# adaLN transformer block: attention with reciprocal-cubic weights and gated feed-forward

A Trainium2 kernel in raw Bass, and a series of changes to it. Each change is traced through the code, then its result is given.

Five instruction queues each run the same schedule of steps `s` from -16 to 159, sixteen steps to a block `b`, so that attention for one block overlaps the projections of the next and the feed-forward of the earlier ones. PE forms scores in `Z`, row maxima inputs in `SA` (some of the first ones in `Z`), the value products in `OP` and, the gate products apart, the other products of the steps, listed per block in `MISC`, mostly in `MB`. ScalarE squares, takes reciprocal roots and empties most banks; VectorE forms the cubic and the maxima; Pool squares the cubic, normalises, and prepares `woG`, `W2G`, `xb` and `x1k`; SP moves data to and from DRAM. For each product in `MISC`, `s_made` counts its completion and `s_taken` its evacuation, and PE writes `MB` again only after the `s_taken` count of the `MISC` product before in it. The residual enters through identity matmuls, `xb` into the `x1` product and `x1k` into the `y` product.

## The inputs

The reference program's inputs, by name, type and shape:

~~~text
L0_attn_x: float32 [8, 512, 128]
L0_attn_w_qkv: float32 [384, 128]
L0_attn_w_out: float32 [128, 128]
L0_attn_b_out: float32 [128]
L0_ffn_k0: bool [256, 512]
L0_ffn_k1: bool [512, 512]
L0_ffn_k2: bool [512, 128]
L0_ffn_s0: float32 []
L0_ffn_s1: float32 []
L0_ffn_s2: float32 []
L0_c: float32 [8, 128]
L0_wmod: float32 [128, 768]
~~~

## The kernel

This version passes the check below. Parts that the changes do not touch are left out, as marked.

~~~python
from contextlib import ExitStack
import numpy as np
import concourse.bass as bass
from concourse import mybir
F32 = mybir.dt.float32
F32R = mybir.dt.float32r
U8 = mybir.dt.uint8
ALU = mybir.AluOpType
ACT = mybir.ActivationFunctionType
RSQRT = ACT.Abs_reciprocal_sqrt
AX_X = mybir.AxisListType.X
P = 128
B = 8
S = 512
D = 128
H = 16
HD = D // H
QUAD = 4
NQ = H // QUAD
TB = S // P
HALF = 2 * S
F = 512
KC = F // P
PARTS = 2
EPS = 1e-5
SCALE = HD ** -0.5
C_HI = -1634.0 / 1024.0
C_LO = -3091.0 / 2.0 ** 23
ROOT = 1.0 + C_HI + C_LO
SQ_SHIFT = -1.5 * ROOT
CUB_ADD = 3.0 + 0.75 * ROOT * ROOT
R_PROD = 4 * HD
R_MAX = R_PROD
R_CON = R_MAX + 2
ROWS = 64
PLACES_Q = ((0, 2), (1, 3))
PLACES_K = ((0, 1), (2, 3))
FIRST_UNITS = 12
GROUPS = B * H
RING = 4
AHEAD = 7
BEHIND = 2
AV_BEHIND = 5
LOADS = 4
M_DMAS = 8
FIRST = -1
CHUNKS = 4
assert CHUNKS == KC == TB
MAIN = [
# ... lines 50 to 60 left out
MISC = {b: MAIN for b in range(B - 1)}
# ... lines 62 to 73 left out
]
MISC[B] = [
    ("l1_1", -2, [(0, "c", 2), (1, "d", 2)]), ("l1_2", -2, [(4, "d", 4)]), ("l1_3", -2, [(5, "c", 4)]),
    ("x1", -1, [(8, "a", 4)]), ("y", -2, [(8, "c", 4)]), ("h2T", -1, [(11, "c", 4)]),
    ("l0_0", -1, [(12, "a", 4)]), ("l0_1", -1, [(12, "c", 4)]),
    ("l0_2", -1, [(13, "a", 4)]), ("l0_3", -1, [(13, "c", 4)]),
    ("l1_0", -1, [(14, "a", 2), (14, "c", 2)]), ("l1_1", -1, [(15, "a", 2), (15, "c", 2)]),
]
MISC[B + 1] = [
    ("l1_2", -2, [(0, "a", 2), (0, "c", 2)]), ("l1_3", -2, [(1, "a", 2), (1, "c", 2)]),
    ("y", -2, [(2, "a", 4)]),
]
MAIN_AT = {"xbg": 6, "wog": 5, "den_sq": 6, "den_inv": 7, "att": 7, "st2": 9, "mv2": 10, "rs2": 11, "x1n": 11,
           "w2g": 8, "st1": 6, "mv1": 7, "rs1": 9, "xn": 10}
AT = {b: MAIN_AT for b in range(FIRST, B)}
AT[B - 1] = MAIN_AT | {"w2g": 4, "st2": 8, "mv2": 8, "rs2": 9, "x1n": 9}
AT[B] = MAIN_AT | {"w2g": 2, "st2": 8, "mv2": 8, "rs2": 9, "x1n": 9}
AT[B + 1] = MAIN_AT | {"w2g": 0}
TAIL = ("att", "x1n")
def live(beta):
    return 0 <= beta < B
def group(m):
    i = m % QUAD
    return m // H, m % H // QUAD, i % 2, i // 2 * 2
def logits_at(m, u):
    i = m % QUAD
    return m // H, m % H // QUAD, i // 2, i % 2 * 2 + u
def adaln_block(nc, x, w_qkv, w_out, b_out, k0, k1, k2, s0, s1, s2, c, wmod, out):
    x_t = x.rearrange("b (t p) d -> p (b t) d", p=P)
    parts_q = nc.dram_tensor("parts_q", (NQ, 2, HD, 4, 2, S), F32, kind="Internal").ap()
    parts_k = nc.dram_tensor("parts_k", (NQ, 2, HD, 4, 2, S), F32, kind="Internal").ap()
    gate_rows = nc.dram_tensor("gate_rows", (B, 3 * D), F32, kind="Internal").ap()
    out_t = out.rearrange("b (t p) d -> p (b t) d", p=P)
    with ExitStack() as ctx:
        def sb(name, shape, dt=F32):
            return ctx.enter_context(nc.sbuf_tensor(name, shape, dt))
        def sem(name):
            return ctx.enter_context(nc.semaphore(name))
        Z = ctx.enter_context(nc.psum_tensor("Z", [P, 2, HALF], F32))
        SA = ctx.enter_context(nc.psum_tensor("SA", [P, 2, S], F32))
        OP = ctx.enter_context(nc.psum_tensor("OP", [P, S], F32))
        MB = ctx.enter_context(nc.psum_tensor("MB", [P, S], F32))
        QH = sb("QH", [P, 2 * NQ, S], F32R)
        KH = sb("KH", [P, 2 * NQ, S], F32R)
        QL = sb("QL", [P, 2 * NQ, S], F32R)
# ... lines 119 to 123 left out
        SQ = sb("SQ", [P, PARTS, S], F32R)
        SK = sb("SK", [P, PARTS, S], F32R)
# ... lines 126 to 128 left out
        OT = sb("OT", [P, 2, S])
# ... lines 130 to 143 left out
        hid = [sb("hid0", [P, KC, S]), sb("hid1", [P, KC, S])]
        y = sb("y", [P, TB, D])
        wq = sb("wq", [P, D])
        wk = sb("wk", [P, D])
        wv = sb("wv", [P, D])
        wo = sb("wo", [P, D])
        W0 = sb("W0", [P, F])
        W1 = sb("W1", [P, KC, F])
        W2 = sb("W2", [P, KC, D])
        ident = sb("ident", [P, P])
        mod = sb("mod", [P, 4, B])
        sv = sb("sv", [P, 3])
        st1 = sb("st1", [P, TB, 6])
        mv1 = sb("mv1", [P, TB, 2])
        rs1 = sb("rs1", [P, TB])
        st2 = sb("st2", [P, TB, 6])
        mv2 = sb("mv2", [P, TB, 2])
        rs2 = sb("rs2", [P, TB])
        nm1 = sb("nm1", [P, TB])
        nm2 = sb("nm2", [P, TB])
        shift = sb("shift", [P, 1])
        eps4 = sb("eps4", [P, TB])
        half4 = sb("half4", [P, TB])
        stage = prob[:, 0, :]
        w_rows = stage[:, 0:4 * D].rearrange("p (k d) -> p k d", k=4)
# ... lines 169 to 218 left out
        s_pv = sem("s_pv")
        s_a = sem("s_a")
        s_mx = sem("s_mx")
        s_mh = sem("s_mh")
        s_ml = sem("s_ml")
        s_mp = sem("s_mp")
        s_con = sem("s_con")
        s_rows = sem("s_rows")
        s_mrow = [sem(f"s_mrow{g}") for g in range(NQ)]
        s_qk = [sem(f"s_qk{g}") for g in range(NQ)]
        s_qh = [sem(f"s_qh{g}") for g in range(NQ)]
        s_ot = sem("s_ot")
        s_gat = [sem(f"s_gat{g}") for g in range(2)]
        s_vq = sem("s_vq")
        s_one = sem("s_one")
        s_kone = sem("s_kone")
        s_made = {m[0]: sem("made_" + m[0]) for m in MAIN}
        s_taken = {m[0]: sem("taken_" + m[0]) for m in MAIN}
        s_xa = sem("s_xa")
        s_xb = sem("s_xb")
        s_st1 = sem("s_st1")
        s_mv1 = sem("s_mv1")
        s_rs1 = sem("s_rs1")
        s_ve1 = sem("s_ve1")
        s_ve2 = sem("s_ve2")
# ... lines 244 to 255 left out
        def need(eng, s, n):
            if n > 0:
                eng.wait_ge(s, n)
        order = [(b, i) for b in range(FIRST, B + 2) for i, m in enumerate(MISC[b]) if live(b + m[1])]
        late = [(b, i) for b, i in order if b >= B]
        banks = [MB[:, :], SA[:, 0, :], SA[:, 1, :]]
        def bank_of(b, i):
            if b == FIRST and MISC[b][i][0] == "k":
                return SA[:, 0, :], None
            if (b, i) in late:
                k = late.index((b, i))
                if 0 < k < len(banks):
                    return banks[k], None
                if k:
                    return banks[k % len(banks)], late[k - len(banks)]
            at = order.index((b, i)) - 1
            if at >= 0 and order[at][0] == FIRST and MISC[FIRST][order[at][1]][0] == "k":
                at -= 1
            return MB[:, :], order[at] if at >= 0 else None
        def unit_bank(m, u):
            k = 2 * m + u
            return Z[:, k % 3 - 1, :].rearrange("p (e s) -> p e s", e=2) if k < FIRST_UNITS and k % 3 else SA
        def unit_before(m, u):
            k = 2 * m + u
            return k - 2 if k <= FIRST_UNITS else k
        def steps(body):
            for s in range(FIRST * H, (B + 2) * H):
                body(s)
        def at(s, name, beta_off, b, n):
            return AT[b][name] == n and live(b + beta_off)
        block = ctx.enter_context(nc.Block())
        def write_parts(eng, name, beta):
            src, dst, places = (SQ, parts_q, PLACES_Q) if name == "q" else (SK, parts_k, PLACES_K)
            for a in range(PARTS):
                if a == 0:
                    eng.wait_ge(s_hi, 2 * beta + "qk".index(name) + 1)
                elif beta == 0:
                    eng.wait_ge(s_taken[name], 1)
                else:
                    eng.wait_ge(s_lo, 2 * (beta - 1) + "qk".index(name) + 1)
                for place in places[a]:
                    to = dst[:, :, :, place].rearrange("g e d r s -> (g e d) r s")
                    eng.dma_start(to, src[:, a, :].bitcast(F32)).then_inc(s_parts[name], 16)
        def read_parts(eng, to, of, g, s_done):
            for e in range(2):
                eng.dma_start(to[ROWS * e:ROWS * e + R_PROD, 2 * g:2 * g + 2, :].bitcast(F32),
                              of[g, e].rearrange("d c r s -> (d c) (r s)")).then_inc(s_done[g], 16)
        def pe_setup(pe):
            pe.wait_ge(s_id, 2)
            pe.wait_ge(s_silu, 3)
            nc.tensor.transpose(MB[:, 0:B], c_sil, ident[0:B, 0:B]).then_inc(s_csT, 1)
            pe.wait_ge(ld_w, 3 * 16)
            for i in range(4):
                mm = nc.tensor.transpose(SA[:, 0, i * D:(i + 1) * D], w_rows[:, i, :], ident[:, :])
            mm.then_inc(s_wT, 1)
            pe.wait_ge(s_csil, 1)
            for n, i in enumerate((0, 1, 3, 4)):
                mm = nc.tensor.matmul(MB[:, 64 + n * B:64 + (n + 1) * B], wm[:, i * D:(i + 1) * D], csil,
                                 start=True, stop=True)
            mm.then_inc(s_modp, 1)
            pe.wait_ge(s_mod, 1)
            pe.wait_ge(s_wcp, 1)
        def pe_gates(pe):
            for n, i in enumerate((2, 5)):
                mm = nc.tensor.matmul(SA[0:B, 1, n * D:(n + 1) * D], csil, wm[:, i * D:(i + 1) * D],
                                      start=True, stop=True)
            mm.then_inc(s_gatep, 1)
        def misc_product(pe, b, i, chunks):
            name, off = MISC[b][i][:2]
# ... lines 325 to 327 left out
            if first and prev:
                pb, pi = prev
                pe.wait_ge(s_taken[MISC[pb][pi][0]], pb + MISC[pb][pi][1] + 1)
            elif first and (b, i) in late:
                pe.wait_ge(s_mp, NQ * B)
            bank4 = bank.rearrange("p (t d) -> p t d", t=TB)
            if name == "hT":
                pe.wait_ge(s_xn, beta + 1)
                for t in range(TB):
                    mm = nc.tensor.transpose(bank4[:, t, :], xn[:, t, :], ident[:, :])
            elif name in "qk":
                pe.wait_ge(s_taken["hT"], beta + 1)
                mm = nc.tensor.matmul(bank, (wq if name == "q" else wk)[:, :], hT[:, :], start=True, stop=True)
            elif name == "v":
                for t in range(TB):
                    mm = nc.tensor.matmul(bank4[:, t, :], hT[:, t * P:(t + 1) * P], wv[:, :], start=True, stop=True)
            elif name == "x1":
                pe.wait_ge(s_att, beta + 1)
                pe.wait_ge(s_wog, beta + 1)
                pe.wait_ge(s_xbg, beta + 1)
                for t in range(TB):
                    nc.tensor.matmul(bank4[:, t, :], num[:, t * P:(t + 1) * P], woG[:, :], start=True, stop=False)
                    mm = nc.tensor.matmul(bank4[:, t, :], ident[:, :], xb[:, t, :], start=False, stop=True)
            elif name == "h2T":
                pe.wait_ge(s_x1n, beta + 1)
                for t in range(TB):
                    mm = nc.tensor.transpose(bank4[:, t, :], x1n[:, t, :], ident[:, :])
            elif name[:2] == "l0":
                pe.wait_ge(s_taken["h2T"], beta + 1)
                if beta == 0:
                    pe.wait_ge(s_wts, 2)
                    pe.wait_ge(s_W0, 2)
                m = int(name[3])
                mm = nc.tensor.matmul(bank, W0[:, m * P:(m + 1) * P], h2T[:, :], start=True, stop=True)
            elif name[:2] == "l1":
                if first:
                    for m in range(KC):
                        pe.wait_ge(s_taken[f"l0_{m}"], beta + 1)
                m = int(name[3])
                for kc in chunks:
                    mm = nc.tensor.matmul(bank, W1[:, kc, m * P:(m + 1) * P], hid[0][:, kc, :],
                                          start=(kc == 0), stop=(kc == KC - 1))
            elif name == "y":
                if first:
                    pe.wait_ge(s_w2g, beta + 1)
                    pe.wait_ge(s_x1k, beta + 1)
                    for m in range(KC):
                        pe.wait_ge(s_taken[f"l1_{m}"], beta + 1)
                for t in chunks:
                    for kc in range(KC):
                        nc.tensor.matmul(bank4[:, t, :], hid[1][:, kc, t * P:(t + 1) * P], W2G[:, kc, :],
                                         start=(kc == 0), stop=False)
                    mm = nc.tensor.matmul(bank4[:, t, :], ident[:, :], x1k[:, t, :], start=False, stop=True)
            if last:
                mm.then_inc(s_made[name], 1)
        def pe_step(pe, s):
            b, n = s // H, s % H
            def misc(place):
                for i, (_, off, pieces) in enumerate(MISC[b]):
                    done = 0
                    for step, where, count in pieces:
                        if (step, where) == (n, place) and live(b + off):
                            misc_product(pe, b, i, range(done, done + count))
                        done += count
            def scores(m, h):
# ... lines 393 to 405 left out
                for e in range(2):
                    rows = slice(ROWS * e, ROWS * (e + 1))
                    mm = nc.tensor.matmul(Z[:, h, e * S:(e + 1) * S], KH[rows, 2 * g + r, keys], QH[rows, 2 * g + r, :],
                                          start=True, stop=True)
                mm.then_inc(s_z, 1)
            def logits(m, u):
                if not 0 <= m < GROUPS:
# ... lines 413 to 419 left out
                for e in range(2):
                    rows = slice(ROWS * e, ROWS * (e + 1))
                    mm = nc.tensor.matmul(unit_bank(m, u)[:, e, :], QL[rows, 2 * g + r, qt * P:(qt + 1) * P],
                                          KH[rows, 2 * g + r, :], start=True, stop=True)
                mm.then_inc(s_a, 1)
            def with_v(s):
                quad, tb = (s - AV_BEHIND) // QUAD, (s - AV_BEHIND) % QUAD
# ... lines 427 to 434 left out
                for j in range(QUAD):
                    hh = QUAD * g + j
                    slot = prob[:, tb // 2 * 2 + j // 2, :].rearrange("p (h e q) -> p h e q", h=2, e=2)
                    mm = nc.tensor.matmul(OP[32 * j:32 * j + 2 * HD, :], Vq[:, tb, hh, :, :].rearrange("p d a -> p (d a)"),
                                          slot[:, tb % 2, j % 2, :],
                                          start=(tb == 0), stop=(tb == TB - 1), skip_group_check=True)
                mm.then_inc(s_pv, 1)
            m = s + AHEAD
            scores(s + 1, 0)
# ... lines 444 to 453 left out
        def _(pe):
            pe_setup(pe)
            steps(lambda s: pe_step(pe, s))
        def act_setup(act):
            nc.scalar.preload_act_table_set("natural_log_exp_and_others")
            act.wait_ge(ld_c, 16)
            nc.scalar.activation(c_exp, c_rows, ACT.Exp, scale=-1.0).then_inc(s_cexp, 1)
            nc.scalar.preload_act_table_set("abs_reciprocal_sqrt_and_small")
            act.wait_ge(s_shift, 1)
            act.wait_ge(s_mod, 3)
        def act_step(act, s):
            b, n = s // H, s % H
            def square_of(m, h):
                if 0 <= m < GROUPS:
                    i = 2 * m + h
                    act.wait_ge(s_z, i + 1)
                    need(act, s_cv, i - 1)
                    nc.scalar.activation(sq[:, h, :], Z[:, h, :], ACT.Square, bias=shift[:, 0:1]).then_inc(s_sq, 1)
            def prob_of(m):
                if 0 <= m < GROUPS:
                    act.wait_ge(s_fp, m + 1)
                    if m == 0:
                        act.wait_ge(s_wts, 2)
                        act.wait_ge(s_W0, 2)
                        act.wait_ge(s_gw, 16)
                    if m >= RING:
                        act.wait_ge(s_pv, QUAD * ((m - RING) // QUAD) + 2 * (m % QUAD // 2 + 1))
                    nc.scalar.activation(prob[:, m % RING, :], cub[:, m % RING].rearrange("p a n -> p (a n)"), RSQRT)\
                        .then_inc(s_p, 1)
            def take(place):
                for i, (name, off, pieces) in enumerate(MISC[b]):
                    beta = b + off
                    if pieces[-1][:2] == (n, place) and live(beta):
                        bank = bank_of(b, i)[0]
                        act.wait_ge(s_made[name], beta + 1)
                        if name == "hT":
                            need(act, s_made["v"], beta)
                            nc.scalar.activation(hT[:, :], bank, ACT.Identity, scale=mod[:, 1, beta:beta + 1],
                                                 bias=mod[:, 0, beta:beta + 1]).then_inc(s_taken["hT"], 1)
                        elif name in "qk":
                            dst = SQ if name == "q" else SK
                            need(act, s_parts[name], beta * 4 * 16)
                            scale = SCALE if name == "q" else 1.0
                            if beta == 0:
                                nc.scalar.activation(dst[:, 0, :], bank, ACT.Copy, scale=scale).then_inc(s_hi, 1)
                            else:
                                nc.scalar.activation(dst[:, 1, :].bitcast(F32), bank, ACT.Copy, scale=scale)\
                                    .then_inc(s_taken[name], 1)
                        elif name == "x1":
                            need(act, s_x1k, beta)
                            need(act, s_x1n, beta)
                            nc.scalar.activation(x1[:, :, :].rearrange("p t d -> p (t d)"), bank, ACT.Copy)\
                                .then_inc(s_taken["x1"], 1)
                        elif name == "y":
                            need(act, s_out, 16 * beta)
                            nc.scalar.activation(y[:, :, :].rearrange("p t d -> p (t d)"), bank, ACT.Copy)\
                                .then_inc(s_taken["y"], 1)
                        elif name == "v":
                            need(act, s_vq, NQ * beta)
                            nc.scalar.activation(Vn[:, :, :, :].rearrange("p t h d -> p (t h d)"), bank, ACT.Copy)\
                                .then_inc(s_taken["v"], 1)
                        elif name == "h2T":
                            need(act, s_made["l0_3"], beta)
                            nc.scalar.activation(h2T[:, :], bank, ACT.Identity, scale=mod[:, 3, beta:beta + 1],
                                                 bias=mod[:, 2, beta:beta + 1]).then_inc(s_taken["h2T"], 1)
                        else:
                            layer, j = int(name[1]), int(name[3])
                            if j == 0:
                                need(act, s_made["y" if layer else "l1_3"], beta)
                            nc.scalar.activation(hid[layer][:, j, :], bank, ACT.Relu, scale=sv[:, layer:layer + 1])\
                                .then_inc(s_taken[name], 1)
            def take_numerators(s):
                quad, tb = (s - AV_BEHIND) // QUAD, (s - AV_BEHIND) % QUAD
                if 0 <= quad < B * NQ and tb == TB - 1:
                    act.wait_ge(s_pv, QUAD * (quad + 1))
                    need(act, s_gat[quad % 2], quad // 2 * QUAD * 16)
                    nc.scalar.activation(OT[:, quad % 2, :], OP[:, :], ACT.Copy).then_inc(s_ot, 1)
            square_of(s + 1, 0)
            take("a")
            if at(s, "den_inv", -1, b, n):
                act.wait_ge(s_dsq, b)
                nc.scalar.activation(den, den, RSQRT).then_inc(s_dinv, 1)
            square_of(s + 1, 1)
            take("c")
            take_numerators(s)
            if at(s, "den_sq", -1, b, n):
                for g in range(2):
                    act.wait_ge(s_gat[g], b * (NQ // 2) * QUAD * 16)
                nc.scalar.activation(den, den, ACT.Square).then_inc(s_dsq, 1)
            prob_of(s - BEHIND)
            take("d")
            if b == FIRST and n == 1:
                write_parts(nc.scalar, "k", 0)
                act.wait_ge(s_kone, 1)
                act.wait_ge(s_parts["k"], 4 * 16)
                read_parts(nc.scalar, KH, parts_k, 0, s_qk)
        @block.scalar
        def _(act):
            act_setup(act)
            steps(lambda s: act_step(act, s))
        def dve_setup(dve):
# ... lines 555 to 565 left out
            dve.wait_ge(s_cexp, 1)
            nc.vector.tensor_scalar(c_exp, c_exp, 1.0, None, ALU.add).then_inc(s_silu, 1)
            dve.wait_ge(s_silu, 1)
            nc.vector.reciprocal(c_inv, c_exp).then_inc(s_silu, 1)
# ... lines 570 to 593 left out
        def dve_gates(dve):
            dve.wait_ge(s_gatep, 1)
            nc.vector.tensor_copy(g_in, SA[0:B, 1, 0:2 * D]).then_inc(s_gate, 1)
            dve.wait_ge(s_gate, 1)
            nc.vector.tensor_scalar(g_sign, g_in, 0.0, 2.0, ALU.is_ge, ALU.mult)
            nc.vector.tensor_scalar(g_abs, g_in, -1.0, None, ALU.mult).then_inc(s_gate, 1)
            dve.wait_ge(s_gate, 2)
            nc.vector.tensor_tensor(g_abs, g_abs, g_in, ALU.max).then_inc(s_gate, 1)
            dve.wait_ge(s_gate, 3)
            nc.vector.tensor_scalar(g_abs, g_abs, 0.25, None, ALU.max)
            nc.vector.tensor_scalar(g_sign, g_sign, -1.0, None, ALU.add).then_inc(s_gate, 1)
            dve.wait_ge(s_gate, 4)
            nc.vector.tensor_tensor(g_sign, g_sign, g_abs, ALU.mult).then_inc(s_gate, 1)
            dve.wait_ge(s_gate, 5)
            dve.wait_ge(ld_s, 4 * 16)
            nc.vector.tensor_scalar(g_row[:, 0:D], g_sign[:, 0:D], 1.0, None, ALU.mult)
            nc.vector.tensor_tensor(g_row[:, D:2 * D], g_sign[:, 0:D], bo8, ALU.mult)
            nc.vector.tensor_scalar(g_row[:, 2 * D:3 * D], g_sign[:, D:2 * D], sv[0:B, 2:3], None, ALU.mult)\
                .then_inc(s_gate, 1)
            nc.vector.tensor_scalar(sv[:, 0:2], sv[:, 0:2], 2.0, None, ALU.mult).then_inc(s_sv, 1)
            nc.vector.memset(OP[:, :], 0.0)
            dve.wait_ge(s_sv, 1)
            dve.wait_ge(ld_k, 3 * 16)
            nc.vector.tensor_tensor(W0[:, :], k0u[:, 0, :], k0u[:, 1, :], ALU.subtract).then_inc(s_W0, 1)
            dve.wait_ge(s_W0, 1)
            nc.vector.tensor_scalar(W0[:, :], W0[:, :], 2.0, None, ALU.mult).then_inc(s_W0, 1)
        def dve_step(dve, s):
            b, n = s // H, s % H
            def cubic(m, h):
                if 0 <= m < GROUPS:
                    dve.wait_ge(s_sq, 2 * m + h + 1)
                    need(dve, s_p, m + 1 - RING)
                    if m == 0 and h == 0:
                        dve.wait_ge(s_rows, 2 * 16)
                    nc.vector.scalar_tensor_tensor(cub[:, m % RING, h, :], sq[:, h, :], CUB_ADD, Z[:, h, :],
                                                   ALU.add, ALU.mult).then_inc(s_cv, 1)
            def maxima(m, u):
                if not 0 <= m < GROUPS:
                    return
                _, _, r, qt = logits_at(m, u)
                dve.wait_ge(s_a, 2 * m + u + 1)
                to = mx[:, m // QUAD % 2, :].rearrange("p (e c) -> p e c", e=2)[:, :, TB * r + qt]
                nc.vector.tensor_reduce(to, unit_bank(m, u)[:, :, :], AX_X, ALU.max).then_inc(s_mx, 1)
            def of_maxima(m, stage):
                if not (0 < m <= GROUPS and m % QUAD == 0):
                    return
                quad = m // QUAD - 1
                i = quad % 2
                raw = mx[:, i, :].rearrange("p (e c) -> p e c", e=2)
                if stage == 0:
                    dve.wait_ge(s_mx, 2 * m)
                    nc.vector.tensor_scalar(ms[:, i, :, 0, :], raw, -1.0, None, ALU.mult).then_inc(s_mh, 1)
                elif stage == 1:
                    dve.wait_ge(s_mh, quad + 1)
                    nc.vector.scalar_tensor_tensor(ms[:, i, :, 1, :], raw, -1.0, ms[:, i, :, 0, :].bitcast(F32),
                                                   ALU.mult, ALU.subtract).then_inc(s_ml, 1)
                else:
                    dve.wait_ge(s_ml, quad + 1)
                    if quad >= 2:
                        dve.wait_ge(s_mrow[(quad - 2) % NQ], ((quad - 2) // NQ + 1) * M_DMAS * 16)
                    nc.vector.transpose(mp[:, i, :], ms[:, i].rearrange("p e a c -> p (e a c)").bitcast(F32))\
                        .then_inc(s_mp, 1)
            def split(b, n):
                for i, (name, off, pieces) in enumerate(MISC[b]):
                    if name in "qk" and b + off == 0 and pieces[-1][0] + 1 == n:
                        src = SQ if name == "q" else SK
                        dve.wait_ge(s_hi, "qk".index(name) + 1)
                        nc.vector.scalar_tensor_tensor(src[:, 1, :], bank_of(b, i)[0], SCALE if name == "q" else 1.0,
                                                       src[:, 0, :].bitcast(F32), ALU.mult, ALU.subtract)\
                            .then_inc(s_taken[name], 1)
            def misc():
                if at(s, "st1", 2, b, n):
                    dve.wait_ge(s_xa, 16 * (b + 3))
                    for t in range(TB):
                        bn = nc.vector.bn_stats(st1[:, t, :], xa[:, t, :])
                    bn.then_inc(s_st1, 1)
                if at(s, "mv1", 2, b, n):
                    dve.wait_ge(s_st1, b + 3)
                    need(dve, s_xn, b + 2)
                    for t in range(TB):
                        bn = nc.vector.bn_aggr(mv1[:, t, :], st1[:, t, :])
                    bn.then_inc(s_mv1, 1)
                if at(s, "st2", -1, b, n):
                    dve.wait_ge(s_taken["x1"], b)
                    for t in range(TB):
                        bn = nc.vector.bn_stats(st2[:, t, :], x1[:, t, :])
                    bn.then_inc(s_st2, 1)
                if at(s, "mv2", -1, b, n):
                    dve.wait_ge(s_st2, b)
                    need(dve, s_x1n, b - 1)
                    for t in range(TB):
                        bn = nc.vector.bn_aggr(mv2[:, t, :], st2[:, t, :])
                    bn.then_inc(s_mv2, 1)
                if b == B and at(s, "att", -1, b, n):
                    dve.wait_ge(s_dinv, b)
                    nc.vector.tensor_tensor(num, num, den, ALU.mult).then_inc(s_att, 1)
                if b == B and at(s, "x1n", -1, b, n):
                    dve.wait_ge(s_rs2, b)
                    need(dve, s_made["h2T"], b - 1)
                    for t in range(TB):
                        last = nc.vector.tensor_scalar(x1n[:, t, :], x1[:, t, :], mv2[:, t, 0:1], rs2[:, t:t + 1],
                                                       ALU.subtract, ALU.mult)
                    last.then_inc(s_x1n, 1)
            m = s + AHEAD
            cubic(s, 0)
            of_maxima(m, 0)
            maxima(m, 0)
            of_maxima(m, 1)
            split(b, n)
            cubic(s, 1)
            of_maxima(m, 2)
            maxima(m, 1)
            misc()
            if b == FIRST and n == 3:
                dve_gates(dve)
        @block.vector
        def _(dve):
            dve_setup(dve)
            steps(lambda s: dve_step(dve, s))
        def root_of(pool, beta, mv, rs, s_ve, s_done):
            nc.gpsimd.tensor_tensor(rs[:, :], mv[:, :, 1], eps4[:, :], ALU.add).then_inc(s_ve, 1)
            pool.wait_ge(s_ve, beta + 1)
            nc.gpsimd.tensor_tensor(rs[:, :], rs[:, :], half4[:, :], ALU.pow).then_inc(s_done, 1)
        def pool_setup(pool):
            nc.gpsimd.memset(ident[:, :], 0.0).then_inc(s_id, 1)
            pool.wait_ge(s_id, 1)
            nc.gpsimd.affine_select(out=ident[:, :], in_=ident[:, :], compare_op=ALU.not_equal, fill=1.0, base=0,
# ... lines 721 to 728 left out
            pool.wait_ge(ld_k, 3 * 16)
            nc.gpsimd.tensor_scalar(W1[:, :, :], k1u, 2.0, -1.0, ALU.mult, ALU.add).then_inc(s_wts, 1)
            nc.gpsimd.tensor_scalar(W2[:, :, :], k2u, 2.0, -1.0, ALU.mult, ALU.add).then_inc(s_wts, 1)
            nc.gpsimd.memset(QL[:, :, :].bitcast(F32), 0.0).then_inc(s_one, 1)
            nc.gpsimd.memset(QH[:, :, :].bitcast(F32), 0.0).then_inc(s_one, 1)
        def pool_step(pool, s):
            b, n = s // H, s % H
            def square_of(m):
                if 0 <= m < GROUPS:
                    pool.wait_ge(s_cv, 2 * (m + 1))
                    ff = cub[:, m % RING].rearrange("p a n -> p (a n)")
                    nc.gpsimd.tensor_tensor(ff, ff, ff, ALU.mult).then_inc(s_fp, 1)
            def normalise(beta, k, src, mv, rs, nm, dst, s_rs, s_free, s_nm, s_done):
                pool.wait_ge(s_rs, beta + 1)
                nc.gpsimd.tensor_tensor(nm[:, :], mv[:, :, 0], rs[:, :], ALU.mult).then_inc(s_nm, 1)
                pool.wait_ge(s_nm, 2 * k + 1)
                nc.gpsimd.tensor_scalar(nm[:, :], nm[:, :], -1.0, 0.0, ALU.mult, ALU.add).then_inc(s_nm, 1)
                pool.wait_ge(s_nm, 2 * k + 2)
                need(pool, s_free, beta)
                for t in range(TB):
                    last = nc.gpsimd.tensor_scalar(dst[:, t, :], src[:, t, :], rs[:, t:t + 1], nm[:, t:t + 1],
                                                   ALU.mult, ALU.add)
                last.then_inc(s_done, 1)
            def parts_of(beta, name):
                if beta >= B:
                    return
                src = SQ if name == "q" else SK
                i = 2 * beta + "qk".index(name)
                pool.wait_ge(s_taken[name], beta + 1)
                nc.gpsimd.tensor_scalar(src[:, 0, :], src[:, 1, :].bitcast(F32), 1.0, 0.0, ALU.mult, ALU.add)\
                    .then_inc(s_hi, 1)
                pool.wait_ge(s_hi, i + 1)
                nc.gpsimd.tensor_tensor(src[:, 1, :], src[:, 1, :].bitcast(F32), src[:, 0, :].bitcast(F32), ALU.subtract)\
                    .then_inc(s_lo, 1)
            def v_in(beta, g):
                if live(beta):
                    i = NQ * beta + g
                    pool.wait_ge(s_taken["v"], beta + 1)
                    need(pool, s_pv, QUAD * (i + 1 - NQ))
                    hs = slice(QUAD * g, QUAD * (g + 1))
                    nc.gpsimd.tensor_copy(Vq[:, :, hs, :, 0], Vn[:, :, hs, :]).then_inc(s_vq, 1)
            if n == 0 and live(b - 2):
                pool.wait_ge(s_taken["x1"], b - 1)
                need(pool, s_taken["y"], b - 2)
                nc.gpsimd.tensor_scalar(x1k[:, :, :], x1[:, :, :], 1.0, 0.0, ALU.mult, ALU.add).then_inc(s_x1k, 1)
            if n in (1, 2) and 0 <= b < B:
                parts_of(b + 1, "qk"[n - 1])
# ... lines 776 to 779 left out
            if at(s, "wog", -1, b, n):
                pool.wait_ge(s_gA, 16 * b)
                need(pool, s_made["x1"], b - 1)
                nc.gpsimd.tensor_tensor(woG[:, :], wo[:, :], gA[:, 0:D], ALU.mult).then_inc(s_wog, 1)
            if at(s, "xbg", -1, b, n):
                pool.wait_ge(s_gA, 16 * b)
                pool.wait_ge(s_xb, 16 * b)
                for t in range(TB):
                    tt = nc.gpsimd.tensor_tensor(xb[:, t, :], xb[:, t, :], gA[:, D:2 * D], ALU.add)
                tt.then_inc(s_xbg, 1)
            if b < B and at(s, "att", -1, b, n):
                pool.wait_ge(s_dinv, b)
                nc.gpsimd.tensor_tensor(num, num, den, ALU.mult).then_inc(s_att, 1)
            if at(s, "w2g", -2, b, n):
                pool.wait_ge(s_gB, 16 * (b - 1))
                need(pool, s_made["y"], b - 2)
                for kc in range(KC):
                    tt = nc.gpsimd.tensor_tensor(W2G[:, kc, :], W2[:, kc, :], gB[:, :], ALU.mult)
                tt.then_inc(s_w2g, 1)
            if at(s, "rs1", 2, b, n):
                pool.wait_ge(s_mv1, b + 3)
                need(pool, s_xn, b + 2)
                root_of(pool, b + 2, mv1, rs1, s_ve1, s_rs1)
            if at(s, "rs2", -1, b, n):
                pool.wait_ge(s_mv2, b)
                need(pool, s_x1n, b - 1)
                root_of(pool, b - 1, mv2, rs2, s_ve2, s_rs2)
            if at(s, "xn", 2, b, n):
                normalise(b + 2, b + 1, xa, mv1, rs1, nm1, xn, s_rs1, s_made["hT"], s_nm1, s_xn)
            if b < B and at(s, "x1n", -1, b, n):
                normalise(b - 1, b - 1, x1, mv2, rs2, nm2, x1n, s_rs2, s_made["h2T"], s_nm2, s_x1n)
            square_of(s)
        @block.gpsimd
        def _(pool):
            pool_setup(pool)
            steps(lambda s: pool_step(pool, s))
        def sp_setup(sp):
            sp.dma_start(xa[:, :, :], x_t[:, 0:TB, :]).then_inc(s_xa, 16)
            sp.dma_start(c_rows, c).then_inc(ld_c, 16)
            sp.dma_start(w_rows[:, 0:3, :], w_qkv.rearrange("(k p) d -> p k d", p=P)).then_inc(ld_w, 16)
            sp.dma_start(wm, wmod).then_inc(ld_w, 16)
            sp.dma_start(w_rows[:, 3, :], w_out).then_inc(ld_w, 16)
            for i, s in enumerate((s0, s1, s2)):
                sp.dma_start(sv[:, i:i + 1], s.partition_broadcast(P)).then_inc(ld_s, 16)
            sp.dma_start(bo8, b_out.partition_broadcast(B)).then_inc(ld_s, 16)
            sp.dma_start(k0u, k0.rearrange("(a p) n -> p a n", p=P)).then_inc(ld_k, 16)
            sp.dma_start(k1u, k1.rearrange("(a p) n -> p a n", p=P)).then_inc(ld_k, 16)
            sp.dma_start(k2u, k2.rearrange("(a p) n -> p a n", p=P)).then_inc(ld_k, 16)
        def sp_step(sp, s):
            b, n = s // H, s % H
            if n == 0 and live(b - 1):
# ... lines 831 to 833 left out
                sp.dma_start(gA[:, :], gate_rows[b - 1:b, 0:2 * D].partition_broadcast(P)).then_inc(s_gA, 16)
                sp.wait_ge(s_taken["x1"], b - 1) if b > 1 else None
                sp.dma_start(xb[:, :, :], x_t[:, (b - 1) * TB:b * TB, :]).then_inc(s_xb, 16)
            if n == 0 and live(b - 2):
                need(sp, s_w2g, b - 2)
                sp.dma_start(gB[:, :], gate_rows[b - 2:b - 1, 2 * D:3 * D].partition_broadcast(P)).then_inc(s_gB, 16)
            if n == 0 and live(b + 2):
                sp.wait_ge(s_xn, b + 2)
                sp.dma_start(xa[:, :, :], x_t[:, (b + 2) * TB:(b + 3) * TB, :]).then_inc(s_xa, 16)
            if n == 3 and live(b + 1):
                beta = b + 1
# ... lines 845 to 897 left out
        def _(sp):
            sp_setup(sp)
            steps(lambda s: sp_step(sp, s))
            sp.wait_ge(s_out, 16 * B)
_INS = ["L0_attn_x", "L0_attn_w_qkv", "L0_attn_w_out", "L0_attn_b_out", "L0_ffn_k0", "L0_ffn_k1", "L0_ffn_k2",
        "L0_ffn_s0", "L0_ffn_s1", "L0_ffn_s2", "L0_c", "L0_wmod"]
def kernel(**inputs):
# ... lines 905 to 909 left out
    for name in _INS:
# ... lines 911 to 914 left out
        args.append(nc.dram_tensor(name, a.shape, mybir.dt.from_np(a.dtype), kind="ExternalInput").ap())
    out = nc.dram_tensor("out", (B, S, D), F32, kind="ExternalOutput").ap()
# ... lines 917 to 920 left out
~~~

## The check

Each version is built for the chip and then run in the instruction-level simulator with its race detector on. The run must end, and the outputs must be finite and agree with the reference within bounds. A version can fail by a data race (a PSUM bank conflict among them), a semaphore race, a deadlock, NaN or inf, wrong values, a read of memory that it has not written, or a refusal by the build. The simulator fills memory that was never written with NaN and refuses most reads of bytes that still belong to an earlier tile.

## Change 1, to the kernel above

~~~diff
--- before.py
+++ after.py
@@ -370,7 +370,6 @@
             elif name == "y":
                 if first:
                     pe.wait_ge(s_w2g, beta + 1)
-                    pe.wait_ge(s_x1k, beta + 1)
                     for m in range(KC):
                         pe.wait_ge(s_taken[f"l1_{m}"], beta + 1)
                 for t in chunks:
~~~

The change removes PE's wait on `s_x1k` before the first piece of the `y` product, leaving the waits on `s_w2g` and `s_taken["l1_*"]`. Two things are to be checked: whether Pool's write of `x1k` for a block is complete once `s_w2g` has reached `beta + 1`, and whether `x1k` keeps that block's values until PE's identity matmuls have read them.

In `pool_step` the write of `x1k` stands under `if n == 0 and live(b - 2)`, and the `W2G` product under `at(s, "w2g", -2, b, n)`, with n of 8, 4, 2 or 0. Both serve block b - 2 and count once per block; in block 9, where both fall at n = 0, the `x1k` line is printed first. The Trainium skill's TensorE page makes GPSIMD strict FIFO per Q7 core, and its GPSIMD page lets an instruction complete only when all eight cores are done. So when `s_w2g` reaches `beta + 1`, every core has finished its share of `x1k` for that block.

The next write of `x1k` comes at b = beta + 3, behind `need(pool, s_taken["y"], b - 2)`, a count of beta + 1. ScalarE raises that count by copying `y`, after waiting for `s_made["y"]` at beta + 1. That increment sits on the last identity matmul, and matmuls complete in program order, so every read of `x1k` is over before the overwrite.

Verdict: it passes the check.

Result: the version passed the check.

## Change 2, on top of change 1

~~~diff
--- before.py
+++ after.py
@@ -83,6 +83,7 @@
     ("l1_2", -2, [(0, "a", 2), (0, "c", 2)]), ("l1_3", -2, [(1, "a", 2), (1, "c", 2)]),
     ("y", -2, [(2, "a", 4)]),
 ]
+BY_DVE = ("x1", "y")
 MAIN_AT = {"xbg": 6, "wog": 5, "den_sq": 6, "den_inv": 7, "att": 7, "st2": 9, "mv2": 10, "rs2": 11, "x1n": 11,
            "w2g": 8, "st1": 6, "mv1": 7, "rs1": 9, "xn": 10}
 AT = {b: MAIN_AT for b in range(FIRST, B)}
@@ -344,10 +345,8 @@
             elif name == "x1":
                 pe.wait_ge(s_att, beta + 1)
                 pe.wait_ge(s_wog, beta + 1)
-                pe.wait_ge(s_xbg, beta + 1)
                 for t in range(TB):
-                    nc.tensor.matmul(bank4[:, t, :], num[:, t * P:(t + 1) * P], woG[:, :], start=True, stop=False)
-                    mm = nc.tensor.matmul(bank4[:, t, :], ident[:, :], xb[:, t, :], start=False, stop=True)
+                    mm = nc.tensor.matmul(bank4[:, t, :], num[:, t * P:(t + 1) * P], woG[:, :], start=True, stop=True)
             elif name == "h2T":
                 pe.wait_ge(s_x1n, beta + 1)
                 for t in range(TB):
@@ -374,9 +373,8 @@
                         pe.wait_ge(s_taken[f"l1_{m}"], beta + 1)
                 for t in chunks:
                     for kc in range(KC):
-                        nc.tensor.matmul(bank4[:, t, :], hid[1][:, kc, t * P:(t + 1) * P], W2G[:, kc, :],
-                                         start=(kc == 0), stop=False)
-                    mm = nc.tensor.matmul(bank4[:, t, :], ident[:, :], x1k[:, t, :], start=False, stop=True)
+                        mm = nc.tensor.matmul(bank4[:, t, :], hid[1][:, kc, t * P:(t + 1) * P], W2G[:, kc, :],
+                                              start=(kc == 0), stop=(kc == KC - 1))
             if last:
                 mm.then_inc(s_made[name], 1)
         def pe_step(pe, s):
@@ -482,7 +480,7 @@
             def take(place):
                 for i, (name, off, pieces) in enumerate(MISC[b]):
                     beta = b + off
-                    if pieces[-1][:2] == (n, place) and live(beta):
+                    if pieces[-1][:2] == (n, place) and live(beta) and name not in BY_DVE:
                         bank = bank_of(b, i)[0]
                         act.wait_ge(s_made[name], beta + 1)
                         if name == "hT":
@@ -498,15 +496,6 @@
                             else:
                                 nc.scalar.activation(dst[:, 1, :].bitcast(F32), bank, ACT.Copy, scale=scale)\
                                     .then_inc(s_taken[name], 1)
-                        elif name == "x1":
-                            need(act, s_x1k, beta)
-                            need(act, s_x1n, beta)
-                            nc.scalar.activation(x1[:, :, :].rearrange("p t d -> p (t d)"), bank, ACT.Copy)\
-                                .then_inc(s_taken["x1"], 1)
-                        elif name == "y":
-                            need(act, s_out, 16 * beta)
-                            nc.scalar.activation(y[:, :, :].rearrange("p t d -> p (t d)"), bank, ACT.Copy)\
-                                .then_inc(s_taken["y"], 1)
                         elif name == "v":
                             need(act, s_vq, NQ * beta)
                             nc.scalar.activation(Vn[:, :, :, :].rearrange("p t h d -> p (t h d)"), bank, ACT.Copy)\
@@ -660,6 +649,22 @@
                         nc.vector.scalar_tensor_tensor(src[:, 1, :], bank_of(b, i)[0], SCALE if name == "q" else 1.0,
                                                        src[:, 0, :].bitcast(F32), ALU.mult, ALU.subtract)\
                             .then_inc(s_taken[name], 1)
+            def take(b, n, places):
+                for i, (name, off, pieces) in enumerate(MISC[b]):
+                    beta = b + off
+                    if not (name in BY_DVE and pieces[-1][0] == n and pieces[-1][1] in places and live(beta)):
+                        continue
+                    bank4 = bank_of(b, i)[0].rearrange("p (t d) -> p t d", t=TB)
+                    dve.wait_ge(s_made[name], beta + 1)
+                    if name == "x1":
+                        dve.wait_ge(s_xbg, beta + 1)
+                        need(dve, s_x1k, beta)
+                        need(dve, s_x1n, beta)
+                        nc.vector.tensor_tensor(x1[:, :, :], bank4, xb[:, :, :], ALU.add).then_inc(s_taken["x1"], 1)
+                    else:
+                        need(dve, s_x1k, beta + 1)
+                        need(dve, s_out, 16 * beta)
+                        nc.vector.tensor_tensor(y[:, :, :], bank4, x1k[:, :, :], ALU.add).then_inc(s_taken["y"], 1)
             def misc():
                 if at(s, "st1", 2, b, n):
                     dve.wait_ge(s_xa, 16 * (b + 3))
@@ -699,9 +704,12 @@
             maxima(m, 0)
             of_maxima(m, 1)
             split(b, n)
+            if s > FIRST * H:
+                take((s - 1) // H, (s - 1) % H, "cd")
             cubic(s, 1)
             of_maxima(m, 2)
             maxima(m, 1)
+            take(b, n, "a")
             misc()
             if b == FIRST and n == 3:
                 dve_gates(dve)
@@ -737,12 +745,12 @@
                     pool.wait_ge(s_cv, 2 * (m + 1))
                     ff = cub[:, m % RING].rearrange("p a n -> p (a n)")
                     nc.gpsimd.tensor_tensor(ff, ff, ff, ALU.mult).then_inc(s_fp, 1)
-            def normalise(beta, k, src, mv, rs, nm, dst, s_rs, s_free, s_nm, s_done):
+            def normalise(beta, src, mv, rs, nm, dst, s_rs, s_free, s_nm, s_done):
                 pool.wait_ge(s_rs, beta + 1)
                 nc.gpsimd.tensor_tensor(nm[:, :], mv[:, :, 0], rs[:, :], ALU.mult).then_inc(s_nm, 1)
-                pool.wait_ge(s_nm, 2 * k + 1)
+                pool.wait_ge(s_nm, 2 * beta + 1)
                 nc.gpsimd.tensor_scalar(nm[:, :], nm[:, :], -1.0, 0.0, ALU.mult, ALU.add).then_inc(s_nm, 1)
-                pool.wait_ge(s_nm, 2 * k + 2)
+                pool.wait_ge(s_nm, 2 * beta + 2)
                 need(pool, s_free, beta)
                 for t in range(TB):
                     last = nc.gpsimd.tensor_scalar(dst[:, t, :], src[:, t, :], rs[:, t:t + 1], nm[:, t:t + 1],
@@ -804,9 +812,9 @@
                 need(pool, s_x1n, b - 1)
                 root_of(pool, b - 1, mv2, rs2, s_ve2, s_rs2)
             if at(s, "xn", 2, b, n):
-                normalise(b + 2, b + 1, xa, mv1, rs1, nm1, xn, s_rs1, s_made["hT"], s_nm1, s_xn)
+                normalise(b + 2, xa, mv1, rs1, nm1, xn, s_rs1, s_made["hT"], s_nm1, s_xn)
             if b < B and at(s, "x1n", -1, b, n):
-                normalise(b - 1, b - 1, x1, mv2, rs2, nm2, x1n, s_rs2, s_made["h2T"], s_nm2, s_x1n)
+                normalise(b - 1, x1, mv2, rs2, nm2, x1n, s_rs2, s_made["h2T"], s_nm2, s_x1n)
             square_of(s)
         @block.gpsimd
         def _(pool):
~~~

The change moves the additions of `xb` and `x1k` from PE matmuls into a VectorE `take` that replaces ScalarE's copies, and makes `normalise` count by `beta` instead of `k`. Two things are to be checked: whether VectorE's waits in `take` can all be met in its program order, and whether `s_nm1` and `s_nm2` reach `2 * beta + 1` and `2 * beta + 2` at every call.

For block 0 the two `need` lines of the `x1` branch vanish, which leaves `s_made["x1"]` and `s_xbg` at 1. Pool raises `s_xbg` at b = 1, n = 6. The `y` branch asks for `s_x1k` at 1, which Pool raises at b = 2, n = 0. Those waits can be met only if Pool's queue gets past b = -1.

`normalise` for `xn` is first called at b = -1, n = 10, with beta = b + 2 = 1. In the version it starts from, the same call passed k = b + 1 = 0 and waited for 1 and 2, the counts its own two instructions make. Now the first `tensor_tensor` brings `s_nm1` to 1 and Pool waits for 3. The next increment belongs to the `tensor_scalar` behind that wait, so Pool stops. The `x1n` call is unaffected, since its k was already beta.

`s_xn` then never reaches 2. PE stops at `pe.wait_ge(s_xn, beta + 1)` for `hT` of block 1, and ScalarE waits for `s_made["hT"]` at 2. VectorE's `maxima` waits for counts of `s_a` that PE raises, so VectorE stops too. None of them can release Pool: deadlock.

Verdict: it deadlocks.

Result: the version deadlocked.

~~~text
DeadlockException: Deadlock detected!
simulate(): machine quiescent with 26 timeline(s) still parked — deadlock:
  core 0 I-149: parked on DeviceAcquire { device: Engine { engine: PE, component: WAIT_STAGE }, role: OTHER, parts: DeviceParts { mask: 65535, mode: 0 } }
  core 0 I-149: parked on SemWait { wait: SyncWait { sync_type: semaphore, id: 197, ant_name: Some("s_xn"), wait_mode: sem_ge_imm, wait_value: Some(2), wait_reg: None }, receive_overhead_ns: 29 }
  core 0 I-150: parked on DeviceAcquire { device: Engine { engine: PE, component: WAIT_STAGE }, role: OTHER, parts: DeviceParts { mask: 65535, mode: 0 } }
  core 0 I-151: parked on DeviceAcquire { device: Engine { engine: PE, component: WAIT_STAGE }, role: OTHER, parts: DeviceParts { mask: 65535, mode: 0 } }
[cut]
~~~

## Change 3, on top of change 1

This one passes the check and is taken as given; later changes start from it.

~~~diff
--- before.py
+++ after.py
@@ -83,6 +83,7 @@
     ("l1_2", -2, [(0, "a", 2), (0, "c", 2)]), ("l1_3", -2, [(1, "a", 2), (1, "c", 2)]),
     ("y", -2, [(2, "a", 4)]),
 ]
+BY_DVE = ("x1", "y")
 MAIN_AT = {"xbg": 6, "wog": 5, "den_sq": 6, "den_inv": 7, "att": 7, "st2": 9, "mv2": 10, "rs2": 11, "x1n": 11,
            "w2g": 8, "st1": 6, "mv1": 7, "rs1": 9, "xn": 10}
 AT = {b: MAIN_AT for b in range(FIRST, B)}
@@ -344,10 +345,8 @@
             elif name == "x1":
                 pe.wait_ge(s_att, beta + 1)
                 pe.wait_ge(s_wog, beta + 1)
-                pe.wait_ge(s_xbg, beta + 1)
                 for t in range(TB):
-                    nc.tensor.matmul(bank4[:, t, :], num[:, t * P:(t + 1) * P], woG[:, :], start=True, stop=False)
-                    mm = nc.tensor.matmul(bank4[:, t, :], ident[:, :], xb[:, t, :], start=False, stop=True)
+                    mm = nc.tensor.matmul(bank4[:, t, :], num[:, t * P:(t + 1) * P], woG[:, :], start=True, stop=True)
             elif name == "h2T":
                 pe.wait_ge(s_x1n, beta + 1)
                 for t in range(TB):
@@ -374,9 +373,8 @@
                         pe.wait_ge(s_taken[f"l1_{m}"], beta + 1)
                 for t in chunks:
                     for kc in range(KC):
-                        nc.tensor.matmul(bank4[:, t, :], hid[1][:, kc, t * P:(t + 1) * P], W2G[:, kc, :],
-                                         start=(kc == 0), stop=False)
-                    mm = nc.tensor.matmul(bank4[:, t, :], ident[:, :], x1k[:, t, :], start=False, stop=True)
+                        mm = nc.tensor.matmul(bank4[:, t, :], hid[1][:, kc, t * P:(t + 1) * P], W2G[:, kc, :],
+                                              start=(kc == 0), stop=(kc == KC - 1))
             if last:
                 mm.then_inc(s_made[name], 1)
         def pe_step(pe, s):
@@ -482,7 +480,7 @@
             def take(place):
                 for i, (name, off, pieces) in enumerate(MISC[b]):
                     beta = b + off
-                    if pieces[-1][:2] == (n, place) and live(beta):
+                    if pieces[-1][:2] == (n, place) and live(beta) and name not in BY_DVE:
                         bank = bank_of(b, i)[0]
                         act.wait_ge(s_made[name], beta + 1)
                         if name == "hT":
@@ -498,15 +496,6 @@
                             else:
                                 nc.scalar.activation(dst[:, 1, :].bitcast(F32), bank, ACT.Copy, scale=scale)\
                                     .then_inc(s_taken[name], 1)
-                        elif name == "x1":
-                            need(act, s_x1k, beta)
-                            need(act, s_x1n, beta)
-                            nc.scalar.activation(x1[:, :, :].rearrange("p t d -> p (t d)"), bank, ACT.Copy)\
-                                .then_inc(s_taken["x1"], 1)
-                        elif name == "y":
-                            need(act, s_out, 16 * beta)
-                            nc.scalar.activation(y[:, :, :].rearrange("p t d -> p (t d)"), bank, ACT.Copy)\
-                                .then_inc(s_taken["y"], 1)
                         elif name == "v":
                             need(act, s_vq, NQ * beta)
                             nc.scalar.activation(Vn[:, :, :, :].rearrange("p t h d -> p (t h d)"), bank, ACT.Copy)\
@@ -660,6 +649,22 @@
                         nc.vector.scalar_tensor_tensor(src[:, 1, :], bank_of(b, i)[0], SCALE if name == "q" else 1.0,
                                                        src[:, 0, :].bitcast(F32), ALU.mult, ALU.subtract)\
                             .then_inc(s_taken[name], 1)
+            def take(b, n, places):
+                for i, (name, off, pieces) in enumerate(MISC[b]):
+                    beta = b + off
+                    if not (name in BY_DVE and pieces[-1][0] == n and pieces[-1][1] in places and live(beta)):
+                        continue
+                    bank4 = bank_of(b, i)[0].rearrange("p (t d) -> p t d", t=TB)
+                    dve.wait_ge(s_made[name], beta + 1)
+                    if name == "x1":
+                        dve.wait_ge(s_xbg, beta + 1)
+                        need(dve, s_x1k, beta)
+                        need(dve, s_x1n, beta)
+                        nc.vector.tensor_tensor(x1[:, :, :], bank4, xb[:, :, :], ALU.add).then_inc(s_taken["x1"], 1)
+                    else:
+                        need(dve, s_x1k, beta + 1)
+                        need(dve, s_out, 16 * beta)
+                        nc.vector.tensor_tensor(y[:, :, :], bank4, x1k[:, :, :], ALU.add).then_inc(s_taken["y"], 1)
             def misc():
                 if at(s, "st1", 2, b, n):
                     dve.wait_ge(s_xa, 16 * (b + 3))
@@ -699,9 +704,12 @@
             maxima(m, 0)
             of_maxima(m, 1)
             split(b, n)
+            if s > FIRST * H:
+                take((s - 1) // H, (s - 1) % H, "cd")
             cubic(s, 1)
             of_maxima(m, 2)
             maxima(m, 1)
+            take(b, n, "a")
             misc()
             if b == FIRST and n == 3:
                 dve_gates(dve)
~~~

## Change 4, on top of change 3

~~~diff
--- before.py
+++ after.py
@@ -648,7 +648,8 @@
                         dve.wait_ge(s_hi, "qk".index(name) + 1)
                         nc.vector.scalar_tensor_tensor(src[:, 1, :], bank_of(b, i)[0], SCALE if name == "q" else 1.0,
                                                        src[:, 0, :].bitcast(F32), ALU.mult, ALU.subtract)\
-                            .then_inc(s_taken[name], 1)
+                            .then_inc(s_lo, 1)
+                        nc.vector.sem_inc(s_taken[name], 1)
             def take(b, n, places):
                 for i, (name, off, pieces) in enumerate(MISC[b]):
                     beta = b + off
~~~

The change makes the instruction in `split` increment `s_lo` and raises `s_taken[name]` with a separate `sem_inc` on VectorE's queue. Two things are to be checked: whether `s_taken[name]` rises only after `split` has finished reading its bank and writing `SQ` or `SK`, and whether the counts of `s_lo` that `write_parts` waits for still stand for the writes they name.

For `q` of block 0, `split` reads all 512 columns of `MB` and writes part 1 of `SQ`. In the version it starts from, that instruction's completion raised `s_taken["q"]`. Now `nc.vector.sem_inc(s_taken[name], 1)` raises it from the queue. The Trainium skill's PSUM page states that a semaphore operation runs on the sequencer, which waits only until earlier instructions are dispatched. The count can therefore rise while `split` still reads `MB`.

PE's next product in `MB`, such as `v`, whose branch has no wait of its own, is held by `pe.wait_ge(s_taken[MISC[pb][pi][0]], pb + MISC[pb][pi][1] + 1)`; `bank_of` steps back over `k`, which uses `SA`, to `q`. At a count of 1, PE writes `MB` under VectorE's read, in the same bank and partitions, with nothing ordering the two.

`s_lo` is a second fault. `write_parts` waits for 1 and 2 for block 1, meaning Pool's subtractions, but `split` has already added two for block 0. Those DMAs could read part 1 early. They belong to block 1, so the race on `MB` for block 0 is met first.

Verdict: it fails with a data race.

Result: the version failed with a data race.

~~~text
PsumBankConflict: PSUM bank conflict (core 0): PE WRITE(MB) and the earlier DVE READ(MB) both use PSUM bank 7, partitions 0-31, and nothing orders them: the earlier instruction is DVE instruction #30 and engine PE is only synchronized with DVE instructions through #28. Two engines may not access one 2048-byte PSUM bank within the same 32-partition quadrant at the same time, reads included and whether or not their bytes overlap (here partitions 0-127 on DVE and 0-127 on PE): the bank is one single-ported RAM per partition and the hardware does not arbitrate. On trn2 the NEFF runs to completion and NRT reports TRAINIUM_NC_ERROR_TYPE_PSUM_COLLISION (NRT_EXEC_COMPLETED_WITH_ERR, code 1004), a colliding read can return corrupted data and a colliding Activation or DVE write is mostly dropped; measured for every pairing of a PE write, an Activation read or write and a DVE read or write in one block, clean across quadrants and across banks. Order the two with a semaphore wait, or put them on different banks. (neuron-cc's scheduler fences such pairs, in a pass concourse does not run; Tile serializes the accesses to each PSUM bank.)
[cut]
~~~
